# A change to a kernel

A Trainium2 kernel in raw Bass. Each change is traced through the code before it is run; then its result is given, and at the end why.

## The inputs

From the reference program:

~~~python
kernel_name = 'mk_gnn_preln_d4_gnn_r32_9e9c52'
~~~

The reference program's inputs, by name, type and shape:

~~~text
x: float32 [3125, 32]
src: int32 [103125]
dst: int32 [103125]
edge_attr_2: float32 [103125, 2]
edge_attr_3: float32 [103125, 3]
L0_gnn_w: float32 [4, 32, 32]
L0_gnn_fc_w: float32 [1, 64]
L0_gnn_fc_b: float32 [1]
L0_gnn_bias: float32 [32]
L1_gnn_W1_l: float32 [32, 64]
L1_gnn_b1: float32 [64]
L1_gnn_W1_r: float32 [32, 64]
L1_gnn_W2_l: float32 [64, 32]
L1_gnn_b2: float32 [32]
L1_gnn_W2_r: float32 [64, 32]
L2_gnn_g: float32 [32, 96]
L2_gnn_mu: float32 [3, 2]
L2_gnn_sigma: float32 [3, 2]
L2_gnn_root: float32 [32, 32]
L2_gnn_bias: float32 [32]
L3_gnn_stn1_w: float32 [125, 1, 64]
L3_gnn_stn1_b: float32 [64]
L3_gnn_stn2_w: float32 [125, 64, 64]
L3_gnn_stn2_b: float32 [64]
L3_gnn_stn3_w: float32 [64, 64]
L3_gnn_stn3_b: float32 [64]
L3_gnn_stn4_w: float32 [64, 3]
L3_gnn_stn4_b: float32 [3]
L3_gnn_conv_w: float32 [125, 32, 32]
L3_gnn_conv_b: float32 [32]
~~~

## The kernel

This version passes the check below. Parts that the changes do not touch are left out, as marked.

~~~python
from contextlib import ExitStack
import concourse.bass as bass
from concourse import mybir
F32 = mybir.dt.float32
I32 = mybir.dt.int32
BF16 = mybir.dt.bfloat16
ALU = mybir.AluOpType
ACT = mybir.ActivationFunctionType
AX = mybir.AxisListType
P = 128
N = 3125
E = 103125
NB = -(-N // P)
NP = NB * P
NH = NB + 1
HB = 13
STEPS = E // (HB * P) + 1
# ... lines 18 to 23 stand in the diff
HI = NB * 8
WIDE = NP // 4
TALL = -(-N // 32) * 8
F = 32
FAR = F + 5 + 64
EPS_LN = 1e-5
class Order:
    def __init__(self, name, chunk, words, blocks, block_tiles):
        self.name, self.chunk, self.words, self.blocks = name, chunk, words, blocks
        self.block_tiles = block_tiles
        self.pairs, self.odd = divmod(blocks, 2)
        self.turns = (self.pairs + self.odd, self.pairs)
        self.shift = chunk.bit_length() - 1
        self.per_tile = P // chunk
        self.tiles = self.blocks * block_tiles
        self.chunks = self.tiles * self.per_tile
        self.vb = block_tiles * self.per_tile
        self.slots = self.tiles * P
        assert self.chunks >= (E + (chunk - 1) * N) // chunk and self.chunks % P == 0
class Shared:
    pass
class Chain:
    def __init__(self, eng, sem):
        self.eng, self.sem, self.n = eng, sem, 0
    def step(self, ins):
        ins.then_inc(self.sem, 1)
        self.n += 1
        self.eng.wait_ge(self.sem, self.n)
    def put(self, ins):
        ins.then_inc(self.sem, 1)
        self.n += 1
    def wait(self):
        self.eng.wait_ge(self.sem, self.n)
    def restart(self):
        self.eng.sem_clear(self.sem)
        self.n = 0
def new_sem(nc, c, name):
    handle = nc.alloc_semaphore(name)
    c.callback(nc.release_semaphore, handle)
    c.callback(nc.gpsimd.sem_clear, handle)
    return handle
def rows_sem(nc, name):
    return nc.alloc_semaphore(name)
def load_edges(sp, tile, of, width, loaded):
    whole = (STEPS - 1) * HB
    flat = of if width == 1 else of.rearrange("e w -> (e w)")
    sp.dma_start(tile[:, 0:whole * width].rearrange("p (s j) -> p s j", j=HB * width),
                 flat[0:whole * P * width].rearrange("(s p j) -> p s j", p=P, j=HB * width)).then_inc(loaded, 16)
def load_last_edges(sp, tile, of, width, loaded):
    whole = (STEPS - 1) * HB
    full, left = divmod(E - whole * P, HB)
    flat = of if width == 1 else of.rearrange("e w -> (e w)")
    at, done = whole * width, (whole * P + full * HB) * width
    sp.dma_start(tile[0:full, at:at + HB * width], flat[whole * P * width:done].rearrange("(p f) -> p f", p=full)).then_inc(loaded, 16)
    sp.dma_start(tile[full:full + 1, at:at + left * width], flat[done:E * width].rearrange("(p f) -> p f", p=1)).then_inc(loaded, 16)
def stage_setup(nc, g, ins):
    R = g.R
    with ExitStack() as c:
        sb = lambda name, shape, dt: c.enter_context(nc.sbuf_tensor(name, shape, dt))
        sem = lambda name: new_sem(nc, c, name)
        iota_i = sb("su_iota_i", [P, P], I32)
        pidx_i = sb("su_pidx_i", [P, 1], I32)
        node_i = sb("su_node_i", [P, NH], I32)
        node_f = sb("su_node_f", [P, NH], F32)
        pg_i = sb("su_pg_i", [P, 1], I32)
# ... lines 89 to 94 stand in the diff
                 "edge_attr_3": (g.attr["edge_attr_3"], 3, 0.0)}
        assert E > (STEPS - 1) * HB * P and E % HB
        pad_key = sb("su_pad_key", [1, EP - E], I32)
        iotas = sem("su_iotas")
        fills = sem("su_fills")
        copied = sem("su_copied")
        steps = sem("su_steps")
        with nc.Block() as block:
            @block.gpsimd
            def _(pool):
# ... lines 105 to 110 stand in the diff
                    nc.gpsimd.memset(tile[:, (STEPS - 1) * HB * width:], value).then_inc(fills, 1)
                nc.gpsimd.memset(pad_key[:], PAD_KEY).then_inc(fills, 1)
            @block.vector
# ... lines 114 to 120 stand in the diff
                ch.step(nc.vector.memset(g.later[:], 1.0))
                nc.vector.memset(g.later[:, :, 0], 0.0)
                dve.wait_ge(iotas, 3)
                nc.vector.tensor_copy(g.iota_row[:], iota_i[:])
                ch.step(nc.vector.tensor_copy(g.pidx[:], pidx_i[:]))
                nc.vector.tensor_copy(g.digits[:], iota_i[:].unsqueeze(2).to_broadcast([P, P, HB]))
                nc.vector.tensor_scalar(g.minus_pidx[:], g.pidx[:], -1.0, None, ALU.mult)
                ch.step(nc.vector.tensor_copy(node_f[:], node_i[:]))
                nc.vector.tensor_scalar(g.valid[:], node_f[:, 0:NB], float(N), None, ALU.is_lt)
                nc.vector.tensor_copy(g.node_id[:], node_f[:, 0:NB])
                nc.vector.tensor_scalar(pg_i[:], pidx_i[:], R.shift, None, ALU.logical_shift_right)
                ch.step(nc.vector.tensor_scalar(cg_i[:], iota_i[:], R.shift, None, ALU.logical_shift_right))
                nc.vector.tensor_copy(g.sixteenth[:], pg_i[:])
                ch.step(nc.vector.tensor_copy(cg_f[:], cg_i[:]))
                ch.step(nc.vector.tensor_scalar(g.ident[:], g.iota_row[:], g.pidx[:], None, ALU.is_equal))
                nc.vector.tensor_scalar(g.below[:], g.iota_row[:], g.pidx[:], None, ALU.is_gt)
                nc.vector.tensor_scalar(g.before[:], g.iota_row[:], g.pidx[:], None, ALU.is_lt)
                nc.vector.tensor_scalar(R.mask[:], g.iota_row[:, 0:R.per_tile], g.sixteenth[:], None, ALU.is_equal)
                nc.vector.tensor_copy(g.ident_bf[:], g.ident[:])
                nc.vector.tensor_scalar(R.mask_t[:], cg_f[0:R.per_tile, :], g.pidx[0:R.per_tile, :], None, ALU.is_equal)
            @block.sync
            def _(sp):
                for name, (tile, width, _) in edges.items():
                    load_edges(sp, tile, ins[name], width, copied)
                for name in ("src",):
                    sp.dma_start(g.pad[name][0:E].rearrange("(p f) -> p f", p=125),
                                 ins[name].rearrange("(p f) -> p f", p=125)).then_inc(copied, 16)
                for name, tile in g.bias.items():
                    sp.dma_start(tile[:], ins[name].unsqueeze(0).to_broadcast([P, tile.shape[1]])).then_inc(copied, 16)
                sp.wait_ge(fills, 4 + len(edges))
                for name, (tile, width, _) in edges.items():
                    load_last_edges(sp, tile, ins[name], width, copied)
                for name in ("src",):
                    sp.dma_start(g.pad[name][E:EP].rearrange("(p f) -> p f", p=1), pad_key[:]).then_inc(copied, 16)
                sp.dma_start(R.rec.rearrange("(p t) w -> p (t w)", p=P), fill_r[:]).then_inc(copied, 16)
                sp.dma_start(R.keep.rearrange("(p f) -> p f", p=P), goes_on[:]).then_inc(copied, 16)
                for marks in (g.near_marks, g.shift_marks):
                    words = marks.shape[1] * R.chunks // P
                    sp.dma_start(marks.rearrange("(p f) w -> p (f w)", p=P), zeros[:, 0:words]).then_inc(copied, 16)
                sp.wait_ge(copied, (6 + 3 * len(edges) + len(g.bias)) * 16)
def one_hot(nc, g, to, digit):
    shape = [P, to.shape[1], HB]
    return nc.vector.tensor_tensor(to[:], g.digits[:, 0:shape[1], :], digit.unsqueeze(1).to_broadcast(shape), ALU.is_equal)
def stage_histogram(nc, g):
    keys = ("src",)
    k, two = g.R.key, range(2)
    with ExitStack() as c:
        sb = lambda name, shape, dt: c.enter_context(nc.sbuf_tensor(name, shape, dt))
        sem = lambda name: new_sem(nc, c, name)
        lo_i = sb("hi_lo_i", [P, STEPS * HB], I32)
        hi_i = sb("hi_hi_i", [P, STEPS * HB], I32)
        lo1 = [sb(f"hi_lo1_{i}", [P, P, HB], BF16) for i in two]
        hi1 = [sb(f"hi_hi1_{i}", [P, NH, HB], BF16) for i in two]
        count = c.enter_context(nc.psum_tensor("hi_count", [P, NH], F32))
        stored, steps, split = sem("hi_stored"), sem("hi_steps"), sem("hi_split")
        onehots, counted = sem("hi_onehots"), sem("hi_counted")
        with nc.Block() as block:
            @block.sync
            def _(sp):
                for n, key in enumerate(keys):
                    sp.wait_ge(split, n + 1)
                    sp.dma_start(g.pad_lo[key].rearrange("(s p j) -> p s j", p=P, j=HB),
                                 g.lo[key][:].rearrange("p (s j) -> p s j", j=HB)).then_inc(stored, 16)
                sp.wait_ge(stored, 16)
            @block.vector
            def _(dve):
                ch = Chain(dve, steps)
                for key in keys:
                    ch.step(nc.vector.tensor_copy(g.key_f[key][:], g.key_i[key][:]))
                    ch.step(nc.vector.tensor_scalar(lo_i[:], g.key_i[key][:], P - 1, None, ALU.bitwise_and))
                    ch.step(nc.vector.tensor_scalar(hi_i[:], g.key_i[key][:], 7, None, ALU.logical_shift_right))
                    ch.step(nc.vector.tensor_copy(g.lo[key][:], lo_i[:]))
                    ch.step(nc.vector.tensor_copy(g.hi[key][:], hi_i[:]))
                    dve.sem_inc(split, 1)
                def half(step, slot):
                    cols = bass.ds(step * HB, HB)
                    one_hot(nc, g, lo1[slot], g.lo[k][:, cols])
                    one_hot(nc, g, hi1[slot], g.hi[k][:, cols]).then_inc(onehots, 1)
                for slot in two:
                    half(slot, slot)
# ... lines 201 to 216 left out
def stage_starts(nc, g, o):
    with ExitStack() as c:
        sb = lambda name, shape, dt: c.enter_context(nc.sbuf_tensor(f"{name}_{o.name}", shape, dt))
        sem = lambda name: new_sem(nc, c, f"{name}_{o.name}")
        tmp_i = sb("st_tmp_i", [P, NB], I32)
# ... lines 222 to 229 left out
        with nc.Block() as block:
            @block.vector
            def _(dve):
# ... lines 233 to 237 left out
                ch.step(nc.vector.tensor_scalar(tmp_i[:], deg, float(o.chunk - 1), None, ALU.add))
# ... lines 239 to 244 left out
                ch.step(nc.vector.tensor_tensor_scan(upto[:], g.ones[:, 0:NB], total[:], 0.0, ALU.mult, ALU.add))
# ... lines 246 to 250 left out
                ch.step(nc.vector.tensor_scalar(marked[:], marked[:], -1.0, 0.0, ALU.add, ALU.max))
                ch.step(nc.vector.tensor_copy(o.last[:], marked[:]))
                ch.step(nc.vector.tensor_scalar(marked[:], need[:], 1.0, -PAD_START, ALU.min, ALU.mult))
                ch.step(nc.vector.tensor_scalar(marked[:], marked[:], PAD_START, None, ALU.add))
# ... lines 255 to 266 left out
def stage_sort(nc, g, o):
    W = o.words
    A = W - 1
    with ExitStack() as c:
        sb = lambda name, shape, dt: c.enter_context(nc.sbuf_tensor(f"so_{o.name}_{name}", shape, dt))
        ps = lambda name, shape: c.enter_context(nc.psum_tensor(f"so_{o.name}_{name}", shape, F32))
        sem = lambda name: new_sem(nc, c, f"so_{o.name}_{name}")
        two = range(2)
        row = [sb(f"row{i}", [P, P * HB], I32) for i in two]
# ... lines 276 to 280 left out
        same = sb("same", [P, HB, P], BF16)
# ... lines 282 to 286 left out
        slot_i = sb("slot_i", [P, HB], I32)
        part_i = sb("part_i", [P, HB], I32)
        tile_i = sb("tile_i", [P, HB], I32)
        place = [sb(f"place{i}", [P, HB], I32) for i in two]
        rec = [sb(f"rec{i}", [P, HB, W], I32) for i in two]
# ... lines 292 to 302 left out
        with nc.Block() as block:
# ... lines 304 to 323 left out
            def _(dve):
                ch = Chain(dve, steps)
                def digits(step, b, turn, first):
# ... lines 327 to 340 left out
                    nc.vector.tensor_tensor_scan(flat(table[b]), flat(g.later), flat(counts), 0.0, ALU.mult, ALU.add).then_inc(tables, 1)
                    dve.wait_ge(tables, step + 1)
                def places(step, b, turn, first):
# ... lines 344 to 347 left out
                    ch.step(nc.vector.tensor_reduce(slot[:], pick[:], AX.X, ALU.add))
                    ch.step(nc.vector.tensor_add(slot_i[:], slot[:], rank[b][:]))
                    nc.vector.tensor_scalar(part_i[:], slot_i[:], P - 1, None, ALU.bitwise_and)
# ... lines 351 to 353 left out
                    nc.vector.scalar_tensor_tensor(place[b][:], part_i[:], float(o.tiles), tile_i[:], ALU.mult, ALU.add)
# ... lines 355 to 433 left out
def stage_spread(nc, g, name, rows, width, marks, to, scattered=None, by_word=False):
    o = g.R
    per = o.chunks // P
    with ExitStack() as c:
        sb = lambda nm, shape: c.enter_context(nc.sbuf_tensor(f"{name}_{nm}", shape, F32))
        ps = lambda nm, shape: c.enter_context(nc.psum_tensor(f"{name}_{nm}", shape, F32))
        keep, marked = sb("keep", [P, per]), sb("marked", [P, per, width])
        if by_word:
            words = sb("spread", [P, width, per])
            spread, to_v, from_v = words.rearrange("p w f -> p f w"), to.rearrange("w (p f) -> p w f", p=P), words[:]
# ... lines 444 to 447 left out
        goes_on_t, held_t, before = sb("goes_on_t", [width, P]), sb("held_t", [width, P + 1]), sb("before", [P, width])
# ... lines 449 to 454 left out
        with nc.Block() as block:
# ... lines 456 to 468 left out
            def _(dve):
# ... lines 470 to 474 left out
                for k in range(width):
                    ch.put(nc.vector.tensor_tensor_scan(spread[:, :, k], keep[:], marked[:, :, k], 0.0, ALU.mult, ALU.add))
# ... lines 477 to 480 left out
                nc.vector.tensor_tensor_scan(held_t[:, 1:P + 1], goes_on_t[:], ps_ends[:], 0.0, ALU.mult, ALU.add).then_inc(held, 1)
                dve.wait_ge(back, 1)
                ch.step(nc.vector.tensor_copy(before[:], ps_before[:]))
                for k in range(width):
                    nc.vector.tensor_tensor_scan(spread[:, :, k], keep[:], marked[:, :, k], before[:, k:k + 1],
                                                 ALU.mult, ALU.add).then_inc(spreads, 1)
# ... lines 487 to 508 left out
def stage_dense(nc, g, name, src, k, width, dst, weight_parts, collect=None):
# ... lines 510 to 515 left out
    with ExitStack() as c:
        sb = lambda nm, shape, dt=F32: c.enter_context(nc.sbuf_tensor(f"{name}_{nm}", shape, dt))
# ... lines 518 to 524 left out
        with nc.Block() as block:
# ... lines 526 to 554 left out
            def _(pe):
                rows = src[:].rearrange("p b k -> p (b k)")
                def transposes(n):
                    if n >= RING:
                        pe.wait_ge(copied, n - RING + 1)
                    for at, q in enumerate(waves[n]):
                        words = blocks(q) * k
                        last = nc.tensor.transpose(ps_t[n % RING][0:words, at, :], rows[:, q * per * k:q * per * k + words], g.ident[:])
# ... lines 563 to 580 left out
            def _(act):
                for n, qs in enumerate(waves):
# ... lines 583 to 586 left out
                    if len(full) < len(qs):
                        words = blocks(qs[-1]) * k
                        last = nc.scalar.copy(cols[0:words, qs[-1], :], ps_t[n % RING][0:words, len(full), :])
                    last.then_inc(copied, 1)
def layernorm(ch, nc, g, t, out, act):
    b3 = lambda ap: ap.unsqueeze(2).to_broadcast([P, NB, F])
    ch.step(nc.vector.tensor_reduce(t.mean[:], g.x[:], AX.X, ALU.add))
# ... lines 594 to 596 left out
    ch.step(nc.vector.tensor_reduce(t.var[:], t.square[:], AX.X, ALU.add))
    ch.step(nc.vector.tensor_scalar(t.var[:], t.var[:], 1.0 / F, EPS_LN, ALU.mult, ALU.add))
# ... lines 599 to 605 left out
        sb = lambda nm, shape: c.enter_context(nc.sbuf_tensor(f"{name}_{nm}", shape, F32))
# ... lines 607 to 610 left out
def stage_attention_inputs(nc, g, ins):
    with ExitStack() as c:
        sb = lambda name, shape, dt=F32: c.enter_context(nc.sbuf_tensor(name, shape, dt))
# ... lines 614 to 619 left out
        with nc.Block() as block:
# ... lines 621 to 624 left out
            def _(sp):
# ... lines 626 to 630 left out
                sp.dma_start(g.x[0:N - full, NB - 1, :], ins["x"][full:N, :]).then_inc(loaded, 16)
                sp.wait_ge(loaded, 80)
            @block.vector
            def _(dve):
                ch = Chain(dve, steps)
                dve.wait_ge(loaded, 80)
                for half in range(2):
                    ch.step(nc.vector.tensor_mul(prod[:], w[:], fc[:, half * F:(half + 1) * F].unsqueeze(1).to_broadcast([F, 4, F])))
                    ch.step(nc.vector.tensor_reduce(g.att_w[:, half * 4:half * 4 + 4], prod[:], AX.X, ALU.add))
def stage_attention_tables(nc, g, ins):
    with ExitStack() as c:
        sb = lambda name, shape, dt=F32: c.enter_context(nc.sbuf_tensor(name, shape, dt))
# ... lines 643 to 646 left out
        with nc.Block() as block:
# ... lines 648 to 653 left out
            def _(dve):
# ... lines 655 to 658 left out
                ch.step(nc.vector.tensor_scalar(off[:], g.valid[:], BIG, -BIG, ALU.mult, ALU.add))
                ch.step(nc.vector.tensor_add(row[:, :, F + 1:F + 5], g.att[:, :, 4:8], off[:].unsqueeze(2).to_broadcast([P, NB, 4])))
                dve.sem_inc(made, 1)
def stage_attention_spline(nc, g, weights, sums64):
    o = g.R
    C8, S, V = o.per_tile, o.chunk, o.vb
    W, parts = 4 * (F + 1), V // P
    with ExitStack() as c:
        sb = lambda name, shape, dt=F32: c.enter_context(nc.sbuf_tensor(f"at_{name}", shape, dt))
        sem = lambda name: new_sem(nc, c, f"at_{name}")
        two = range(2)
        rec = [sb(f"rec{b}", [P, TB, o.words], I32) for b in two]
# ... lines 671 to 683 left out
        both = sb("both", [F + 1, 4, 2, V])
# ... lines 685 to 697 left out
        factors_in, differences, exps, made, scanned, rows_turned, rows_copied, seen = (
            sem(n) for n in ("factors_in", "differences", "exps", "made", "scanned", "rows_turned", "rows_copied", "seen"))
# ... lines 700 to 709 left out
        with nc.Block() as block:
# ... lines 711 to 809 left out
            def _(dve):
                dve.sem_inc(shifts, 1)
                ch = Chain(dve, steps)
                def join(n, b, first):
# ... lines 814 to 819 left out
                    for h in range(4):
                        ch.put(nc.vector.tensor_tensor_scan(run[b][:, h, :], decay[:, h, :],
                                                            sums[:, h, :, :].rearrange("f t c -> f (t c)"),
                                                            run[1 - b][:, h, V - 1:V], ALU.mult, ALU.add))
                    ch.wait()
                    dve.sem_inc(scanned, 1)
                def differences_of(n, b, turn):
                    dve.wait_ge(line_in[b], turn * 32 + 32)
                    ch.step(nc.vector.tensor_scalar(fade[b], keep[b][:], 1.0e38, -1.0e38, ALU.mult, ALU.add))
                    ch.step(nc.vector.tensor_tensor_scan(upto[b][:], fade[b], line[b], upto[1 - b][:, V - 1:V], ALU.add, ALU.max))
# ... lines 830 to 946 left out
class Spline:
    def __init__(self, nc, c, g, name, fin, fout, sums, near=None, shared=None):
# ... lines 949 to 966 left out
        sb = lambda nm, shape, dt=F32: c.enter_context(nc.sbuf_tensor(f"{name}_{nm}", shape, dt))
# ... lines 968 to 970 left out
        if shared is None:
            self.rec = [sb(f"rec{b}", [P, TB, o.words], I32) for b in range(self.bufs)]
# ... lines 973 to 995 left out
        self.turned, self.copied, self.seen = sem("turned"), sem("copied"), sem("seen")
# ... lines 997 to 1035 left out
    def points(self, dve, ch, m, b, turn, first=False):
# ... lines 1037 to 1082 left out
        if self.fin == 1:
            ch.step(nc.vector.tensor_scalar(far[:, :, 0], self.rec[b][:, :, 0], float(N), None, ALU.is_lt))
# ... lines 1085 to 1103 left out
    def scan(self, dve, ch, m):
# ... lines 1105 to 1108 left out
        nc.vector.tensor_tensor_scan(self.run[:], self.keep[:], self.ps_out[:], self.carry[:], ALU.mult, ALU.add).then_inc(self.scanned, 1)
# ... lines 1110 to 1197 left out
def stage_spline_gathered(nc, g, name, weights, fin, fout, sums, table, near):
    with ExitStack() as c:
# ... lines 1200 to 1203 left out
        R = sl.bufs
# ... lines 1205 to 1260 left out
                def step(n, nxt, turn):
                    sl.outer_products(pe, n)
                    if nxt is not None:
                        sl.near_shifts(pe, n + 1, nxt, turn)
                    sl.through_weights(pe, n)
                    sl.turn(pe, n)
# ... lines 1267 to 1279 left out
def stage_spline_ones(nc, g, name, weights, sums, scattered):
    o = g.R
    C8, V, J, K, OUT = o.per_tile, o.vb, 5, 25, 64
    parts, two = V // P, range(2)
    per_bank = 512 // (J * C8)
    banks = [(t, min(t + per_bank, TB)) for t in range(0, TB, per_bank)]
    with ExitStack() as c:
        sb = lambda nm, shape, dt=F32: c.enter_context(nc.sbuf_tensor(f"{name}_{nm}", shape, dt))
# ... lines 1288 to 1290 left out
        rec = [sb(f"rec{b}", [P, TB, o.words], I32) for b in two]
# ... lines 1292 to 1306 left out
        products, outers, made, turned, copied, out, seen = (
            sem(n) for n in ("products", "outers", "made", "turned", "copied", "out", "seen"))
# ... lines 1309 to 1312 left out
        def all_blocks(eng, one, restart=None):
# ... lines 1314 to 1325 left out
        with nc.Block() as block:
# ... lines 1327 to 1388 left out
            def _(dve):
                ch = Chain(dve, steps)
                def scan(n, b, turn):
# ... lines 1392 to 1397 left out
                    nc.vector.tensor_tensor_scan(run[b][:], keep[b][:], ps_out[:], run[1 - b][:, V - 1:V], ALU.mult, ALU.add).then_inc(scanned, 1)
                def one(n, b, turn):
                    dve.wait_ge(hats, n + 1)
                    ch.put(nc.vector.tensor_scalar(there[:], rec[b][:, :, 0], float(N), None, ALU.is_lt))
# ... lines 1402 to 1419 left out
                nc.vector.tensor_scalar(g.near[:, :, 0:4], g.att[:, :, 0:4], g.fc_b[:], None, ALU.add).then_inc(near_made, 1)
# ... lines 1421 to 1460 left out
def stage_adjacency(nc, g, collect):
    o = g.R
    groups = o.tiles // GROUP
    assert groups % 2 == 0 and o.per_tile * GROUP == P
# ... lines 1465 to 1467 left out
    with ExitStack() as c:
        sb = lambda name, shape, dt: c.enter_context(nc.sbuf_tensor(f"ad_{name}", shape, dt))
        sem = lambda name: new_sem(nc, c, f"ad_{name}")
        two = range(2)
        rec = sb("rec", [P, o.tiles, o.words], I32)
        part_i = sb("part_i", [P, o.tiles], I32)
        lo, cell = sb("lo", [P, o.tiles], BF16), sb("cell", [P, o.tiles], F32)
        iota_i = sb("iota_i", [P, HI], I32)
# ... lines 1476 to 1483 left out
        loaded, iotas, steps, nodes_in, near_out = sem("loaded"), sem("iotas"), sem("steps"), sem("nodes_in"), sem("near_out")
# ... lines 1485 to 1488 left out
        with nc.Block() as block:
            @block.gpsimd
            def _(pool):
                nc.gpsimd.iota(iota_i[:], [[1, HI]], base=0, channel_multiplier=0).then_inc(iotas, 1)
# ... lines 1493 to 1512 left out
            def _(dve):
                ch = Chain(dve, steps)
                dve.wait_ge(iotas, 1)
# ... lines 1516 to 1518 left out
                ch.step(nc.vector.tensor_scalar(part_i[:], rec[:, :, 0], P - 1, None, ALU.bitwise_and))
                ch.step(nc.vector.tensor_copy(lo[:], part_i[:]))
                ch.step(nc.vector.tensor_scalar(part_i[:], rec[:, :, 0], 7, None, ALU.logical_shift_right))
                ch.step(nc.vector.tensor_scalar(cell[:], part_i[:], float(o.per_tile), g.sixteenth[:], ALU.mult, ALU.add))
# ... lines 1523 to 1595 left out
class HeldCounts:
    def __init__(self, nc, c, g, name, groups):
        self.g, self.groups = g, list(groups)
        self.tile = c.enter_context(nc.sbuf_tensor(f"{name}_counts", [P, len(self.groups), NP], BF16))
# ... lines 1600 to 1603 left out
def stage_neighbours(nc, g, name, table, to, beside=None, degree=None, held=(), collect=None, scatter=None):
    o = g.R
    groups = o.tiles // GROUP
# ... lines 1607 to 1609 left out
    banks = -(-NP // BANK)
# ... lines 1611 to 1613 left out
    with ExitStack() as c:
        sb = lambda nm, shape, dt=F32: c.enter_context(nc.sbuf_tensor(f"{name}_{nm}", shape, dt))
        sem = lambda nm: new_sem(nc, c, f"{name}_{nm}")
        most = max(end - at for at, end in waves)
        work = sb("work", [P, NP])
# ... lines 1619 to 1622 left out
        counts = [sb(f"counts{b}", [P, NP], BF16) for b in range(RING)]
# ... lines 1624 to 1632 left out
        with nc.Block() as block:
# ... lines 1634 to 1652 left out
            def _(dve):
# ... lines 1654 to 1673 left out
                for k in range(1, banks, 2):
                    cols = slice(k * BANK, min((k + 1) * BANK, NP))
# ... lines 1676 to 1690 left out
            def _(pe):
                wave = 0
                for n in range(groups):
# ... lines 1694 to 1705 left out
                    for k in range(banks):
                        cols = slice(k * BANK, min((k + 1) * BANK, NP))
# ... lines 1708 to 1724 left out
            def _(act):
                if extra:
                    extra.scalar(act)
                for k in range(0, banks, 2):
                    cols = slice(k * BANK, min((k + 1) * BANK, NP))
                    act.wait_ge(done, k + 1)
                    nc.scalar.copy(sums[:, cols], ps_sum[k][0:W, 0:cols.stop - cols.start]).then_inc(copied_a, 1)
class EdgeWeights:
    def __init__(self, nc, c, g, ins):
        self.nc, self.g, self.ins = nc, g, ins
        self.mu_in, self.sigma_in = ins["L2_gnn_mu"], ins["L2_gnn_sigma"]
        sb = lambda nm, shape, dt=F32: c.enter_context(nc.sbuf_tensor(f"ew_{nm}", shape, dt))
        sem = lambda nm: new_sem(nc, c, f"ew_{nm}")
        self.mu, self.scale, self.diff = sb("mu", [P, 3, 2]), sb("scale", [P, 3, 2]), sb("diff", [P, STEPS * HB, 2])
        self.part_i, self.part_f = self.diff[:, :, 0].bitcast(I32), self.diff[:, :, 1]
        self.loaded, self.filled, self.edges_in, self.dists, self.done = (
            sem(n) for n in ("loaded", "filled", "edges_in", "dists", "done"))
        self.src, self.dst = g.edge_src, sb("dst", [P, STEPS * HB], I32)
# ... lines 1743 to 1745 left out
        last = (STEPS - 1) * HB
# ... lines 1747 to 1757 left out
    def vector(self, dve, ch):
        nc, g, scale, diff, b3 = self.nc, self.g, self.scale, self.diff, [P, STEPS * HB, 2]
        dve.wait_ge(self.edges_in, 48 * len(self.edges))
        ch.put(nc.vector.tensor_scalar(g.edge_src[:], self.src[:], float(N), None, ALU.min))
        ch.step(nc.vector.tensor_scalar(self.part_i, self.dst[:], 2, None, ALU.logical_shift_right))
        ch.step(nc.vector.tensor_copy(g.edge_row[:], self.part_i))
        ch.step(nc.vector.tensor_scalar(self.part_i, self.dst[:], 3, None, ALU.bitwise_and))
# ... lines 1765 to 1769 left out
        ch.step(nc.vector.tensor_scalar(scale[:], scale[:], 1e-15, None, ALU.add))
# ... lines 1771 to 1783 left out
def stage_messages(nc, g, name, table, to):
    half, two = STEPS // 2, range(2)
    COLS = TALL // 2
    chunks = -(-WIDE // P)
    with ExitStack() as c:
        sb = lambda nm, shape, dt=F32: c.enter_context(nc.sbuf_tensor(f"{name}_{nm}", shape, dt))
        ps = lambda nm, shape: c.enter_context(nc.psum_tensor(f"{name}_{nm}", shape, F32))
        sem = lambda nm: new_sem(nc, c, f"{name}_{nm}")
        iota_i, iota = sb("iota_i", [P, TALL], I32), sb("iota", [P, TALL])
        zero = sb("zero", [P, P])
        index = [sb(f"index{b}", [P, HB], I32) for b in two]
# ... lines 1795 to 1802 left out
        iotas, steps, indexed, mixes, ready, summed, all_in, copied, turned, out, stored, taken = (
            sem(n) for n in ("iotas", "steps", "indexed", "mixes", "ready", "summed", "all_in", "copied", "turned", "out", "stored", "taken"))
        with nc.Block() as block:
            @block.gpsimd
            def _(pool):
                nc.gpsimd.iota(iota_i[:], [[1, TALL]], base=0, channel_multiplier=0).then_inc(iotas, 1)
# ... lines 1809 to 1816 left out
            def _(dve):
# ... lines 1818 to 1820 left out
                def one_hots(step, b):
                    for j in range(HB):
                        last = nc.vector.tensor_scalar(row1[b][:, j, :], iota[:], g.edge_row[:, bass.ds(step * HB + j, 1)], None, ALU.is_equal)
# ... lines 1824 to 1844 left out
                dve.wait_ge(iotas, 1)
                ch.step(nc.vector.tensor_copy(iota[:], iota_i[:]))
# ... lines 1847 to 1872 left out
            def _(pe):
                pe.wait_ge(mixes, 1)
                for k in two:
                    nc.tensor.matmul(ps_sum[k][:], zero[:], iota[:, 0:COLS], start=True, stop=False)
# ... lines 1877 to 1884 left out
                for k in two:
                    nc.tensor.matmul(ps_sum[k][:], zero[:], iota[:, 0:COLS], start=False, stop=True).then_inc(all_in, 1)
# ... lines 1887 to 1945 left out
def layers(nc, g, ins, out):
    bc = lambda ap, width: ap.unsqueeze(1).to_broadcast([P, NB, width])
    per_node = lambda ap, width: ap.unsqueeze(2).to_broadcast([P, NB, width])
    def elu(ch, act, to, tmp):
        ch.step(nc.vector.tensor_scalar(tmp, to, 0.0, None, ALU.min))
        act(tmp, ACT.Exp)
        ch.step(nc.vector.tensor_scalar(tmp, tmp, -1.0, None, ALU.add))
        ch.step(nc.vector.scalar_tensor_tensor(to, to, 0.0, tmp, ALU.max, ALU.add))
# ... lines 1954 to 1959 left out
    c, sb = scope()
# ... lines 1961 to 1978 left out
    with c0:
        g.into = sb0("into", [P, NB, F])
        c, sb = scope()
        with c:
            g.edge_src = c.enter_context(nc.sbuf_tensor("edge_src", [P, STEPS * HB], I32))
# ... lines 1984 to 1987 left out
            held = HeldCounts(nc, c1, g, "held", range(g.R.tiles // GROUP)[4::5][:14])
            c2, sb2 = scope()
            with c2:
# ... lines 1991 to 1994 left out
                def work(ch, rows, act, t):
                    ch.step(nc.vector.scalar_tensor_tensor(g.x[:], mean[:], 0.25, g.x[:], ALU.mult, ALU.add))
# ... lines 1997 to 2047 left out
        c, sb = scope()
        with c:
# ... lines 2050 to 2067 left out
            with c2:
# ... lines 2069 to 2074 left out
                stage_nodes(nc, g, "n_p5", [g.bias["L3_gnn_conv_b"]], work,
                            [(out[0:full, :].rearrange("(b p) f -> p b f", p=P), got[:, 0:NB - 1, :]),
                             (out[full:N, :], got[0:N - full, NB - 1, :])])
def build(nc, ins, out):
    g = Shared()
    g.R = Order("r", 16, 4, 37, TB)
    with ExitStack() as c:
        dram = lambda name, shape, dt=F32: nc.dram_tensor(name, shape, dt, kind="Internal").ap()
        sb = lambda name, shape, dt=F32: c.enter_context(nc.sbuf_tensor(name, shape, dt))
        g.pad_lo = {"src": dram("pad_lo_src", [EP], BF16)}
        g.pad = {"src": dram("pad_src", [EP], I32)}
        for o, key, other, attr in ((g.R, "src", "dst", "edge_attr_3"),):
            o.key, o.other, o.attr = key, other, attr
            o.rec = dram(f"rec_{o.name}", [o.slots, o.words], I32)
# ... lines 2089 to 2092 left out
            o.last = sb(f"last_{o.name}", [P, NB], I32)
            o.start = sb(f"start_{o.name}", [P, NB], I32)
            o.inv_degree = sb(f"inv_degree_{o.name}", [P, NB])
        V = g.R.chunks
        g.att_table, g.near_chunk = dram("att_table", [NP, FAR]), dram("near_chunk", [5, V])
        tall = 4 * g.R.tiles
# ... lines 2099 to 2101 left out
        g.table_32, g.table_35 = dram("table_32", [NP, F]), dram("table_35", [NP, F + 3])
        g.sums_into, g.table_96 = dram("sums_into", [NP, F]), dram("table_96", [NP, 3 * F])
        g.adjacent = dram("adjacent", [g.R.chunks, NP], BF16)
# ... lines 2105 to 2108 left out
        g.R.mask_t = sb("mask_t", [g.R.per_tile, P])
        g.iota_row, g.pidx, g.minus_pidx = sb("iota_row", [P, P]), sb("pidx", [P, 1]), sb("minus_pidx", [P, 1])
        g.ident, g.below, g.before = sb("ident", [P, P]), sb("below", [P, P]), sb("before", [P, P])
# ... lines 2112 to 2116 left out
        g.chunk_node = sb("chunk_node", [P, g.R.tiles // GROUP], I32)
# ... lines 2118 to 2122 left out
        with ExitStack() as cs:
# ... lines 2124 to 2128 left out
            g.key_i = {k: sbs(f"key_i_{k}", [P, cols], I32) for k in ("src", "dst")}
# ... lines 2130 to 2144 left out
def kernel(**inputs):
# ... lines 2146 to 2155 left out
    out = nc.dram_tensor("out_dram", (N, F), F32, kind="ExternalOutput").ap()
# ... lines 2157 to 2159 left out
~~~

## The check

Each version is built for the chip and then run in the instruction-level simulator with its race detector on. The run must end, and the outputs must be finite and agree with the reference within bounds. A version can fail by a data race, a semaphore race, a deadlock, NaN or inf, wrong values, a read of memory that it has not written, or a refusal by the build. The simulator fills memory that was never written with NaN and refuses most reads of bytes that still belong to an earlier tile. The race detector takes semaphore waits and drains, with what follows from them, as order. Queue order serves between TensorE's matmuls and transposes, except in the row-tile case below; on another engine it does not order a compute instruction's write after an earlier compute instruction's read, whatever the distance. It also counts as data races, when nothing orders them, two engines on one PSUM bank and 32-partition quadrant, reads included; two matmuls from different row tiles of one tiling mode into one bank and quadrant; and two Pool instructions in which different Q7 cores both read or both write the same 16 partitions, the cores being counted from each operand's start partition. A wait on an engine's compute instruction covers its earlier compute instructions. Most reads of SBUF or PSUM bytes last written under another tensor's name are refused, padding included.

## Change 1, to the kernel above

~~~diff
--- before.py
+++ after.py
@@ -18,6 +18,8 @@
 EP = STEPS * HB * P
 PAD_KEY = NB * P
 PAD_START = 5.0e7
+NONE = 64
+assert N + NONE <= NP
 BIG = 1.0e30
 TB = 32
 GROUP = 16
@@ -89,6 +91,7 @@
         cg_i = sb("su_cg_i", [P, P], I32)
         cg_f = sb("su_cg_f", [P, P], F32)
         fill_r = sb("su_fill_r", [P, R.tiles * R.words], I32)
+        none_i = sb("su_none_i", [P, R.tiles], I32)
         zeros = sb("su_zeros", [P, 5 * R.chunks // P], F32)
         goes_on = sb("su_goes_on", [P, R.marks.shape[0] // P], F32)
         edges = {"src": (g.key_i["src"], 1, PAD_KEY), "dst": (g.key_i["dst"], 1, PAD_KEY),
@@ -105,6 +108,9 @@
                 nc.gpsimd.iota(iota_i[:], [[1, P]], base=0, channel_multiplier=0).then_inc(iotas, 1)
                 nc.gpsimd.iota(pidx_i[:], [[0, 1]], base=0, channel_multiplier=1).then_inc(iotas, 1)
                 nc.gpsimd.iota(node_i[:], [[P, NH]], base=0, channel_multiplier=1).then_inc(iotas, 1)
+                for p in range(0, P, NONE):
+                    last = nc.gpsimd.iota(none_i[p:p + NONE, :], [[0, R.tiles]], base=N, channel_multiplier=1)
+                last.then_inc(iotas, 1)
                 nc.gpsimd.memset(zeros[:], 0.0).then_inc(fills, 1)
                 nc.gpsimd.memset(goes_on[:], 1.0).then_inc(fills, 1)
                 for tile, width, value in edges.values():
@@ -114,7 +120,8 @@
             def _(dve):
                 ch = Chain(dve, steps)
                 ch.step(nc.vector.memset(fill_r[:], 0))
-                nc.vector.memset(fill_r[:].rearrange("p (t w) -> p t w", w=R.words)[:, :, 0], N).then_inc(fills, 1)
+                dve.wait_ge(iotas, 4)
+                nc.vector.tensor_copy(fill_r[:].rearrange("p (t w) -> p t w", w=R.words)[:, :, 0], none_i[:]).then_inc(fills, 1)
                 nc.vector.memset(g.ones[:], 1.0)
                 nc.vector.memset(g.zero[:], 0.0)
                 nc.vector.memset(g.zero_bf[:], 0.0)
~~~

### Trace

1. The diff, hunk by hunk.
- Hunk 1: adds `NONE = 64` and `assert N + NONE <= NP`.
- Hunk 2: adds SBUF tensor `none_i`, `[P, R.tiles]` int32, in `stage_setup`.
- Hunk 3: two Pool iotas into `none_i[p:p + NONE, :]`; the last increments `iotas` by 1.
- Hunk 4: the VectorE memset of word 0 of `fill_r` to N becomes `dve.wait_ge(iotas, 4)` and a `tensor_copy` from `none_i`, still incrementing `fills`.

2. The assert. NB = ceil(3125/128) = 25, NP = 3200. 3125 + 64 = 3189 ≤ 3200, so it holds.

3. Space. `Order("r", 16, 4, 37, TB)` gives tiles = 37 × 32 = 1184, so `none_i` is 4736 bytes per partition. It lives only in the setup scope, beside `fill_r` at 18944 bytes. The persistent tensors of `build` are partly left out, so no total can be formed.

4. The iota loop by hand. Trip p = 0 writes partitions 0–63, 1184 columns, `base=N, channel_multiplier=1`. Trip p = 64 writes partitions 64–127. Both trips together cover every byte of `none_i` under its own name. The values are 3125 plus the channel. Counted from the operand's start, that is 3125–3188, which matches the assert. If counted from partition 0, the second half would hold 3189–3252; the Trainium skill does not say which.

5. Do the two iotas race with each other? The check counts two Pool instructions as a race when different Q7 cores both write the same 16 partitions, with cores counted from each operand's start partition. First iota: cores 0–3 write partitions 0–15 … 48–63. Second iota: start partition 64, so cores 0–3 by that count write 64–79 … 112–127. No 16-partition group is common to the two, so this pair is clear.

6. The neighbours on Pool. No wait stands between any of the Pool instructions in this block. Before the new pair stand the iotas into `iota_i`, `pidx_i` and `node_i`, all starting at partition 0 with 128 partitions. There, partitions 64–79 are written by core 4, 80–95 by core 5, 96–111 by core 6, 112–127 by core 7. The second new iota writes partitions 64–79 with core 0, 80–95 with core 1, and so on. After it, `nc.gpsimd.memset(zeros[:], 0.0)` writes 64–79 with core 4 again. The rule is stated by partitions, not by bytes or tensor. So `iota(node_i[:] …)` against `iota(none_i[64:128, :] …)` has different cores writing the same 16 partitions. Is there an order? `then_inc(iotas, 1)` on `node_i` is never waited on by Pool, and queue order counts only for TensorE. The Trainium skill, GPSIMD Engine Reference, says consecutive Pool instructions are no barrier between the cores: each core starts the next instruction once its own share is done. Nothing closes this pair, nor the pair with the `zeros` memset. The existing partial operand `pad_key[:]` starts at partition 0, so core 0 writes it as in every other instruction; the new iota is the first here with a shifted start.

7. Semaphore `iotas`. The increments are 1, 2, 3 from the old iotas and 4 from the second new iota. `dve.wait_ge(iotas, 4)` needs all four, so no subset meets it. The first new iota carries no increment, and the check's rule that a wait covers the engine's earlier instructions orders it before the copy. The later `dve.wait_ge(iotas, 3)` now comes after the wait for 4 on the same engine, so it is already met. Pool waits on nothing, so no cycle forms.

8. The copy into `fill_r`. `ch.step(nc.vector.memset(fill_r[:], 0))` waits for its own completion before the strided write. Shapes are `[128, 1184]` on both sides, SBUF int32, and values under 2^24 are exact. `fills` counts zeros, goes_on, three edge tiles, pad_key and the copy, 7 in all. `sp.wait_ge(fills, 4 + len(edges))` is 7, and it precedes the DMA that reads `fill_r`.

9. Values downstream. Empty slots now name nodes 3125–3188 instead of 3125. The printed tests are `rec[b][:, :, 0]` `is_lt` `float(N)`, still false. In `stage_adjacency`, `>> 7` gives 24 for 3072–3199, as before, and `& 127` gives 53–116. Tables have NP = 3200 rows, so the indices are in bounds. Whether rows 3126–3188 are written and zero is decided in lines left out.

10. Weighing. Counts, waits and shapes close. The open fault is step 6: the iota starting at partition 64 shares partition groups with unordered full-width Pool writes under different cores. It occurs on every schedule, in the first stage, ahead of any downstream value question. The doubt is whether the detector also requires overlapping bytes; in that case the version would likely pass. The forecast is a data race on Pool.

Verdict before the run: it fails with a data race (chance of passing: 40 in 100).

### Result

The version failed with a data race.

~~~text
RaceCondition: Serialization hazard (Pool instruction with Q7 core 4 writing SBUF partitions 64-79 then Pool instruction with Q7 core 0 writing SBUF partitions 64-79): the earlier instruction is Pool instruction #8 and engine Pool is only synchronized with Pool instructions through #4 when the current instruction issues; two Q7 cores both reading, or both writing, the same 16 SBUF partitions at the same time can corrupt data and hang the Pool engine (seen on trn2 hardware). Make the Pool engine wait for the earlier instruction's completion before it issues the current one.
Earlier instruction:
I-54 :  PL Iota out=[dt.int32@su_node_i_set:[[26, 128], [1, 26]]] pattern=[[128, 26]] base=0 channel_multiplier=1  update:S[su_iotas]++1
Current instruction:
I-56 :  PL Iota out=[dt.int32@su_none_i_set+75776:[[1184, 64], [1, 1184]]] pattern=[[0, 1184]] base=3125 channel_multiplier=1  update:S[su_iotas]++1
~~~

## Trying a fix

Step 6 found it: on partitions 64-79 the `node_i` iota, Pool instruction #8, writes with core 4 and the `none_i` half starting at 64 with core 0, while Pool is synchronized only through #4. The repair needs Pool waits before the loop and before the `zeros` memset.

~~~diff
--- before.py
+++ after.py
@@ -109,7 +109,9 @@
                 nc.gpsimd.iota(pidx_i[:], [[0, 1]], base=0, channel_multiplier=1).then_inc(iotas, 1)
                 nc.gpsimd.iota(node_i[:], [[P, NH]], base=0, channel_multiplier=1).then_inc(iotas, 1)
+                pool.wait_ge(iotas, 3)
                 for p in range(0, P, NONE):
                     last = nc.gpsimd.iota(none_i[p:p + NONE, :], [[0, R.tiles]], base=N, channel_multiplier=1)
                 last.then_inc(iotas, 1)
+                pool.wait_ge(iotas, 4)
                 nc.gpsimd.memset(zeros[:], 0.0).then_inc(fills, 1)
                 nc.gpsimd.memset(goes_on[:], 1.0).then_inc(fills, 1)
~~~

The wait for 3 finishes the three full-width iotas before the shifted one; the wait for 4 finishes that one before `zeros` is filled. Both counts come from earlier Pool instructions, so no deadlock forms, and the fourth increment follows the first three for VectorE's wait for 3. The remaining risks are the channel numbering of the half starting at 64 and left-out readers of rows 3126 to 3188. A pass is likely. Chance of passing: 86 in 100.

The patched version passed the check.

The pass confirms that the two Pool waits remove the reported race, and it shows no further fault; the patched version was not run on a chip. The patch cures the fault and keeps the whole change. It gives up the Pool cores' overlap across the two waits; the first wait also holds the half starting at partition 0, which did not need it. Neither wait was tested alone.

## Why change 1 failed

The check's rule decides the case: two Pool instructions that nothing orders may not have different Q7 cores write the same 16 partitions, the cores being counted from each operand's start partition. Before the change, every printed Pool operand of this block started at partition 0, which kept each group on one core without any wait. The message says such a pair can corrupt data and hang Pool on trn2. A chip run: not run.

The trace in hindsight. The forecast was right, and step 6 decided it.

The result settles step 10's doubt: overlapping bytes are not required, since `su_node_i` and `su_none_i` are different tensors. The failing run does not report the pair with the `zeros` memset. The check's rule covers that pair too, and the patched version orders it, but no run tested it alone.

The patched version keeps the shifted iota and passes. That fits step 4's count from the operand's start, giving 3125–3188, but no run printed the values. Step 9 rested on left-out lines; the pass clears the values that the iotas write, in the simulator only. Step 3 formed no total, as lines are left out; the build accepted the space.

To carry over. When a change adds a Pool instruction whose operand starts at a partition other than 0, map its cores from that start and compare with every Pool instruction that nothing orders against it, reads with reads and writes with writes, whatever the tensors.
